# Query projection copy-out: order of the two ScalarE reads of bank_a, and the semaphore that releases q_tok and the bank

A Trainium2 kernel in raw Bass, reviewed for correctness before it was run.

## The reference

~~~python
import numpy as np
import jax
import jax.numpy as jnp
def _softmax(x, axis=-1):
    return jax.nn.softmax(x, axis=axis)
def _gelu(x):
    return jax.nn.gelu(x, approximate=True)
def _silu(x):
    return jax.nn.silu(x)
def _sigmoid(x):
    return jax.nn.sigmoid(x)
def _layernorm(x, axis=-1, eps=1e-05):
    m = jnp.mean(x, axis=axis, keepdims=True)
    v = jnp.var(x, axis=axis, keepdims=True)
    return (x - m) / jnp.sqrt(v + eps)
def _scatter_add(tgt, idx, src, axis=0):
    return tgt.at[idx].add(src)
def _segment_sum(src, seg, n):
    return jax.ops.segment_sum(src, seg, n)
kernel_name = 'mk_seq_preln_d1_jaxref_r8_2951e1'
def setup_inputs(seed: int=0):
    np.random.seed(seed)
    _w = jnp.asarray
    def _L0_attn_setup():
        import jax, jax.numpy as jnp
        import numpy as np
        DIM = 128
        HEADS = 16
        DIM_HEAD = 64
        SCALE = 16.0
        EPS = 1e-05
        def layernorm(x, g):
            mean = jnp.mean(x, axis=-1, keepdims=True)
            var = jnp.var(x, axis=-1, keepdims=True)
            return (x - mean) * jax.lax.rsqrt(var + EPS) * g
        def l2norm(t):
            return t / jnp.maximum(jnp.linalg.norm(t, axis=-1, keepdims=True), 1e-12)
        key = jax.random.key(seed)
        ks = jax.random.split(key, 5)
        inner = HEADS * DIM_HEAD
        x = jax.random.normal(ks[0], (2, 256, DIM), dtype=jnp.float32)
        Wq = jax.random.normal(ks[1], (inner, DIM), dtype=jnp.float32) * 0.02
        Wkv = jax.random.normal(ks[2], (2 * DIM_HEAD, DIM), dtype=jnp.float32) * 0.02
        Wout = jax.random.normal(ks[3], (DIM, inner), dtype=jnp.float32) * 0.02
        g1 = jnp.ones((DIM,), dtype=jnp.float32)
        g2 = jnp.ones((DIM,), dtype=jnp.float32)
        return {'x': x, 'g1': g1, 'Wq': Wq, 'Wkv': Wkv, 'Wout': Wout, 'g2': g2}
    _L0_attn_in = _L0_attn_setup()
    def _L0_ffn_setup():
        import jax, jax.numpy as jnp
        import numpy as np
        import math
        N_EXP = 8
        TOP_K = 2
        CAPACITY_FACTOR = 1.25
        def _capacity(num_tokens):
            cap = math.floor(TOP_K * CAPACITY_FACTOR * num_tokens / N_EXP)
            cap += cap % 2
            return int(cap)
        key = jax.random.key(seed)
        k1, k2, k3, k4 = jax.random.split(key, 4)
        B, C, d = (4, 128, 128)
        x = jax.random.normal(k1, (B, C, d), dtype=jnp.float32)
        w_g = jax.random.normal(k2, (d, N_EXP), dtype=jnp.float32) * 0.02
        c_fc = jax.random.normal(k3, (N_EXP, d, 4 * d), dtype=jnp.float32) * 0.02
        c_proj = jax.random.normal(k4, (N_EXP, 4 * d, d), dtype=jnp.float32) * 0.02
        return {'x': x, 'w_g': w_g, 'c_fc': c_fc, 'c_proj': c_proj}
    _L0_ffn_in = _L0_ffn_setup()
    _d = {'L0_attn_x': _L0_attn_in['x'], 'L0_attn_g1': _L0_attn_in['g1'], 'L0_attn_Wq': _L0_attn_in['Wq'], 'L0_attn_Wkv': _L0_attn_in['Wkv'], 'L0_attn_Wout': _L0_attn_in['Wout'], 'L0_attn_g2': _L0_attn_in['g2'], 'L0_ffn_w_g': _L0_ffn_in['w_g'], 'L0_ffn_c_fc': _L0_ffn_in['c_fc'], 'L0_ffn_c_proj': _L0_ffn_in['c_proj']}
    _x0 = _d['L0_attn_x']
    _d['L0_attn_x'] = jax.random.normal(jax.random.fold_in(jax.random.key(seed), 1), (8, 512, 128), dtype=_x0.dtype)
    del _x0
    return _d
def reference(L0_attn_x, L0_attn_g1, L0_attn_Wq, L0_attn_Wkv, L0_attn_Wout, L0_attn_g2, L0_ffn_w_g, L0_ffn_c_fc, L0_ffn_c_proj):
    def _L0_attn_ref(x, g1, Wq, Wkv, Wout, g2):
        import jax, jax.numpy as jnp
        import numpy as np
        DIM = 128
        HEADS = 16
        DIM_HEAD = 64
        SCALE = 16.0
        EPS = 1e-05
        def layernorm(x, g):
            mean = jnp.mean(x, axis=-1, keepdims=True)
            var = jnp.var(x, axis=-1, keepdims=True)
            return (x - mean) * jax.lax.rsqrt(var + EPS) * g
        def l2norm(t):
            return t / jnp.maximum(jnp.linalg.norm(t, axis=-1, keepdims=True), 1e-12)
        b, n, _ = x.shape
        xn = layernorm(x, g1)
        q = xn @ Wq.T
        kv = xn @ Wkv.T
        k, v = (kv[..., :DIM_HEAD], kv[..., DIM_HEAD:])
        q = q.reshape(b, n, HEADS, DIM_HEAD).transpose(0, 2, 1, 3)
        q = q * SCALE
        q, k = (l2norm(q), l2norm(k))
        srt = np.sqrt(SCALE).astype(np.float32)
        q, k = (q * srt, k * srt)
        sim = jnp.einsum('bhid,bjd->bhij', q, k)
        max_neg = -jnp.finfo(sim.dtype).max
        causal_mask = jnp.triu(jnp.ones((n, n), dtype=bool), 1)
        sim = jnp.where(causal_mask, max_neg, sim)
        attn = jax.nn.softmax(sim.astype(jnp.float32), axis=-1).astype(sim.dtype)
        out = jnp.einsum('bhij,bjd->bhid', attn, v)
        out = out.transpose(0, 2, 1, 3).reshape(b, n, HEADS * DIM_HEAD)
        out = out @ Wout.T
        return layernorm(out, g2)
    def _L0_ffn_ref(x, w_g, c_fc, c_proj):
        import jax, jax.numpy as jnp
        import numpy as np
        import math
        N_EXP = 8
        TOP_K = 2
        CAPACITY_FACTOR = 1.25
        def _capacity(num_tokens):
            cap = math.floor(TOP_K * CAPACITY_FACTOR * num_tokens / N_EXP)
            cap += cap % 2
            return int(cap)
        B, C, d = x.shape
        T = B * C
        cap = _capacity(T)
        xt = x.reshape(T, d)
        logits = xt @ w_g
        top_v, top_i = jax.lax.top_k(logits, TOP_K)
        full = jnp.full_like(logits, -jnp.inf)
        full = full.at[jnp.arange(T)[:, None], top_i].set(top_v)
        probs = jax.nn.softmax(full, axis=-1)
        exp_mask = jax.nn.one_hot(top_i, N_EXP, dtype=jnp.int32)
        exp_mask = jnp.transpose(exp_mask, (1, 0, 2))
        exp_rank = jnp.cumsum(exp_mask.reshape(TOP_K * T, N_EXP), axis=0) - 1
        exp_rank = exp_rank.reshape(TOP_K, T, N_EXP)
        exp_mask = exp_mask * (exp_rank < cap).astype(jnp.int32)
        exp_rank = jnp.sum(exp_mask * exp_rank, axis=-1)
        exp_weights = exp_mask.astype(x.dtype) * probs[None]
        rank_oh = jax.nn.one_hot(exp_rank, cap, dtype=x.dtype)
        cb_weight = jnp.einsum('kte,ktc->tec', exp_weights, rank_oh)
        sec_mask = (cb_weight != 0).astype(x.dtype)
        exp_batches = jnp.einsum('tec,td->ecd', sec_mask, xt)
        h = jax.nn.gelu(jnp.einsum('ecd,edf->ecf', exp_batches, c_fc), approximate=False)
        exp_out = jnp.einsum('ecf,efd->ecd', h, c_proj)
        out = cb_weight.reshape(T, N_EXP * cap) @ exp_out.reshape(N_EXP * cap, d)
        return out.reshape(B, C, d)
    x = L0_attn_x
    x = x + _L0_attn_ref(_layernorm(x, axis=-1), L0_attn_g1, L0_attn_Wq, L0_attn_Wkv, L0_attn_Wout, L0_attn_g2)
    x = x + _L0_ffn_ref(_layernorm(x, axis=-1), L0_ffn_w_g, L0_ffn_c_fc, L0_ffn_c_proj)
    return x
_drawn_inputs = setup_inputs
def setup_inputs(seed=0):
    import zlib
    import numpy as np
    out = dict(_drawn_inputs(seed))
    spreads = {'L0_attn_g1': (1.0, 0.2), 'L0_attn_g2': (1.0, 0.2)}
    factors = {}
    for name, (base, spread) in spreads.items():
        noise = np.random.default_rng([zlib.crc32(name.encode()), seed]).standard_normal(out[name].shape)
        drawn = base * np.exp(spread * noise) if base else spread * noise
        out[name] = jnp.asarray(drawn.astype(out[name].dtype))
    for name, factor in factors.items():
        out[name] = (out[name] * factor).astype(out[name].dtype)
    return out
~~~

## The kernel before

This version failed with a data race:

~~~text
RaceCondition: Single-core race (core 0)
READ(q_tok) without proper synchronization with prior op WRITE(q_tok) which is Activation instruction #8, but this READ is only synchronized with Activation instructions through #7.
Prior Instruction I-909 : ACT TensorCopy out=[dt.float32@q_tok_set+3072:[[4096, 128], [1, 512]]] in=[dt.float32@bank_a_set:[[512, 128], [1, 512]]]  update:S[q_copied]++1
Current Instruction I-176 :  PL TensorTensor out=[dt.float32@q_tok_set+3072:[[4096, 128], [1, 512]]] in=[dt.float32@q_tok_set+3072:[[4096, 128], [1, 512]], dt.float32@q_unit_set+24:[[64, 128], [1, 8], [0, 64]]] op=AluOpType.mult  update:S[q_normed]++1
~~~

Parts that the change does not touch are left out, as marked.

~~~python
from contextlib import ExitStack
import numpy as np
import concourse.bass as bass
from concourse import mybir
ALU = mybir.AluOpType
ACT = mybir.ActivationFunctionType
F32 = mybir.dt.float32
BF16 = mybir.dt.bfloat16
F32R = mybir.dt.float32r
U32 = mybir.dt.uint32
I32 = mybir.dt.int32
AX_X = mybir.AxisListType.X
P = 128
TOPK = 2
EPS = 1e-5
SCALE = 16.0
CAPACITY_FACTOR = 1.25
A_JOBS = {
    1: [["xnT"], ["kv"], ["q0"]],
    2: [["q1"], ["q2"], ["q3"]],
    3: [["q4"], ["q5"], ["q6"]],
    4: [["q7"], ["qT0"], ["qT1"]],
# ... lines 23 to 26 left out
Q_SUMS = {2: [0], 3: [1, 2, 3], 4: [4, 5, 6], 5: [7]}
Q_SCALES = {3: 0, 5: 1}
ROOT_STEPS = 10
def build(nc, x, g1, wqT, wkvT, woT, g2, w_g, c_fc, c_proj, out):
    B, N, D = x.shape
    NT = N // P
    T = B * N
    HD = wqT.shape[1]
    DH = wkvT.shape[1] // 2
    H = HD // DH
    PAIRS = H // 2
    E = w_g.shape[1]
    F = c_fc.shape[2]
    FC = F // P
    CAP = int(TOPK * CAPACITY_FACTOR * T / E)
    CAP += CAP % 2
    CT = CAP // P
    GT = 2
    GR = CT // GT
    ROW = D + 2
    FAR = 1.0e6
    TINY_Q = (1e-12 / SCALE) ** 2
    TINY_K = 1e-24
    PADS = 16
# ... lines 51 to 55 left out
    dispatch = nc.dram_tensor("dispatch", [E * CAP, ROW], F32, kind="Internal").ap()
    combine = nc.dram_tensor("combine", [TOPK * T, D], F32, kind="Internal").ap()
# ... lines 58 to 61 left out
    with ExitStack() as ctx:
        def sb(name, shape, dt=F32):
            return ctx.enter_context(nc.sbuf_tensor(name, shape, dt))
        def ps(name, shape, dt=F32):
            return ctx.enter_context(nc.psum_tensor(name, shape, dt))
        def sem(name):
            return ctx.enter_context(nc.semaphore(name))
# ... lines 69 to 91 left out
        xnT_hi = sb("xnT_hi", [P, N], F32R)
        xnT_lo = sb("xnT_lo", [P, N], F32R)
        kv_sb = sb("kv_sb", [P, NT, 2 * DH])
        k_sq = sb("k_sq", [P, NT, DH])
        k_ss = sb("k_ss", [P, NT])
        k_tmp = sb("k_tmp", [P, NT])
        k_rn = sb("k_rn", [P, NT])
        k_two = sb("k_two", [P, NT, 2, DH])
        q_tok = sb("q_tok", [P, NT, HD])
        q_sq = sb("q_sq", [P, 8, N])
        q_ss = sb("q_ss", [P, NT, 8])
        q_tmp = sb("q_tmp", [P, NT, 8])
        q_rn = sb("q_rn", [P, NT, 8])
        q_unit = sb("q_unit", [P, 2, NT, 8])
        kT_hi = sb("kT_hi", [P, N], F32R)
        kT_lo = sb("kT_lo", [P, N], F32R)
        qT = sb("qT", [P, PAIRS, 2, N], F32R)
        v_one = sb("v_one", [P, NT, DH + 1])
        probs = sb("probs", [P, 2, 2, 1280])
        rsum = sb("rsum", [P, 2, NT])
        o_tok = sb("o_tok", [P, 2, NT, 2 * DH])
        oT = sb("oT", [P, PAIRS, N])
        x_res = sb("x_res", [P, NT, D])
        y_tok = sb("y_tok", [P, NT, D])
        yn = sb("yn", [P, NT, D])
        x1_all = sb("x1_all", [P, B * NT, D])
        c_stats = sb("c_stats", [P, NT, 6])
        c_mv = sb("c_mv", [P, NT, 2])
        c_var = sb("c_var", [P, NT])
        c_tmp = sb("c_tmp", [P, NT])
        c_rstd = sb("c_rstd", [P, NT])
        rows = sb("rows", [P, NT, TOPK, ROW])
        x1T = sb("x1T", [P, N])
        logits = sb("logits", [P, NT, E])
        lg_rest = sb("lg_rest", [P, NT, E])
        eq = sb("eq", [P, NT, E])
        top = sb("top", [P, TOPK, NT])
        pick = sb("pick", [P, TOPK, NT])
        mask = sb("mask", [P, NT, TOPK, E], BF16)
        gap = sb("gap", [P, NT])
        gap_exp = sb("gap_exp", [P, NT])
        den = sb("den", [P, NT])
        w1 = sb("w1", [P, NT])
        count = sb("count", [P, TOPK, E])
        rank = sb("rank", [P, NT, TOPK, E])
        rank_sel = sb("rank_sel", [P, NT, TOPK])
        first_sel = sb("first_sel", [P, NT, E])
        first_cnt = sb("first_cnt", [P, NT])
        place = sb("place", [P, NT, TOPK])
        over = sb("over", [P, NT, TOPK])
        slot_f = sb("slot_f", [P, NT, TOPK])
        slot_u = sb("slot_u", [P, NT, TOPK], U32)
        fc_sb = [sb(f"fc_sb{u}", [P, F]) for u in range(2)]
        proj_sb = [sb(f"proj_sb{u}", [P, FC, D]) for u in range(2)]
        xt = [sb(f"xt{u}", [P, CT, ROW]) for u in range(2)]
        dest_u = [sb(f"dest_u{u}", [P, CT], U32) for u in range(2)]
        xtT = sb("xtT", [P, 2, GT * P])
        hT = sb("hT", [P, 2, FC, GT * P])
        y_sb = sb("y_sb", [P, 2, GT, D])
        hT_flat = hT[:].rearrange("p a c n -> p (a c n)")
        wq_in_sb = hT_flat[:, 0:HD]
        wkv_in_sb = hT_flat[:, HD:HD + 2 * DH]
        scores = [ps(f"scores{i}", [P, 2, 512]) for i in range(2)]
        pv = [ps(f"pv{i}", [P, 512]) for i in range(2)]
        bank_a = ps("bank_a", [P, 512])
        bank_c = ps("bank_c", [P, 512])
        pv_v = [t[:, 0:NT * (DH + 1)].rearrange("p (t d) -> p t d", t=NT) for t in pv]
        h_ps = [t[:].rearrange("p a (c n) -> p (a c) n", n=GT * P) for t in scores]
        (wq_in, wkv_in, wo_in, wg_in, g_in, init_done, x_loaded, xres_loaded,
         consts_ready, pool_const, memset_ready) = [sem(n) for n in (
            "wq_in", "wkv_in", "wo_in", "wg_in", "g_in", "init_done", "x_loaded", "xres_loaded",
            "consts_ready", "pool_const", "memset_ready")]
        (scores_ready, exp_done, masked, pv_ready, o_normed) = [sem(n) for n in (
            "scores_ready", "exp_done", "masked", "pv_ready", "o_normed")]
        (xn_once_ready, xn_ready, xnT_ps, xnT_hi_ready, xnT_ready, kv_ps, kv_out, q_ps, q_copied, q_squared,
         q_summed, q_root, q_normed, k_root, k_normed, kT_ps, kT_hi_ready, kT_ready, qT_ps, qT_hi_ready, qT_ready,
         v_ready, w_hi_ready, w_split) = [sem(n) for n in (
            "xn_once_ready", "xn_ready", "xnT_ps", "xnT_hi_ready", "xnT_ready", "kv_ps", "kv_out", "q_ps", "q_copied",
            "q_squared", "q_summed", "q_root", "q_normed", "k_root", "k_normed", "kT_ps", "kT_hi_ready", "kT_ready",
            "qT_ps", "qT_hi_ready", "qT_ready", "v_ready", "w_hi_ready", "w_split")]
        (oT_ps, oT_ready, y_ps, y_copied, y_normed, y_scaled, x1_ready, rows_ready, x1T_ps, x1T_ready, lg_ps,
         lg_ready, gap_ready, gap_exp_ready, mask_ready, rank_ps, rank_out, slots_ready, dispatched) = [sem(n) for n in (
            "oT_ps", "oT_ready", "y_ps", "y_copied", "y_normed", "y_scaled", "x1_ready", "rows_ready", "x1T_ps",
            "x1T_ready", "lg_ps", "lg_ready", "gap_ready", "gap_exp_ready", "mask_ready", "rank_ps", "rank_out",
            "slots_ready", "dispatched")]
        (ln_step, k_step, qn_step, rs_step, c_step, r_step, rank_step) = [sem(n) for n in (
            "ln_step", "k_step", "qn_step", "rs_step", "c_step", "r_step", "rank_step")]
        waits_apart = sem("waits_apart")
        w_loaded = [sem(f"w_loaded{u}") for u in range(2)]
        xt_loaded = [sem(f"xt_loaded{u}") for u in range(2)]
        (xtT_ps, xtT_ready, h_ready, gelu_done, y2_ps, y2_ready, dest_ready) = [sem(n) for n in (
            "xtT_ps", "xtT_ready", "h_ready", "gelu_done", "y2_ps", "y2_ready", "dest_ready")]
        sent = [sem(f"sent{i}") for i in range(2)]
        comb_loaded = [sem(f"comb_loaded{i}") for i in range(4)]
        (comb_sum, out_ready, stored) = [sem(n) for n in ("comb_sum", "out_ready", "stored")]
        block = ctx.enter_context(nc.Block())
        def past(n):
            return max(n, 0) if isinstance(n, int) else n
        def batches(eng, run):
            run(0, False, True)
            with eng.Fori(1, B - 1) as b:
                run(b, True, True)
            run(B - 1, True, False)
        def score_blocks(s):
            return {0: [(0, 0, 512, 0)], 1: [(1, 128, 384, 0), (3, 384, 128, 384)], 2: [(2, 256, 256, 0)]}[s]
        def prob_block(jt, it):
            return {0: it * P, 1: 512 + (it - 1) * P, 2: 1024 + (it - 2) * P, 3: 896}[jt]
        W_ITERS = E // 2
        GROUPS = 2 * GR
        def expert_pairs(eng, run):
            run(0)
            with eng.Fori(1, W_ITERS - 1) as m:
                run(m)
            run(W_ITERS - 1)
        comb_a = q_sq[:].rearrange("p a n -> p (a n)").rearrange("p (t d) -> p t d", d=D)
        comb_b = oT[:].rearrange("p a n -> p (a n)").rearrange("p (t d) -> p t d", d=D)
        @block.sync
        def _(sp):
            sp.dma_start(x_in[:], x_t[0]).then_inc(x_loaded, 16)
            sp.dma_start(wkv_in_sb, wkvT).then_inc(wkv_in, 16)
            sp.dma_start(wq_in_sb, wqT).then_inc(wq_in, 16)
            sp.dma_start(x_res[:], x_t[0]).then_inc(xres_loaded, 16)
            sp.dma_start(wo_sb[:], woT.rearrange("(c p) d -> p c d", p=P)).then_inc(wo_in, 16)
            sp.dma_start(wg_sb[:], w_g).then_inc(wg_in, 16)
            sp.wait_ge(memset_ready, 3)
            sp.dma_start(combine_init, zero_rows[:].unsqueeze(1).broadcast_to(
                [P, combine_init.shape[1], 4 * D])).then_inc(init_done, 16)
            def next_x(b):
                sp.wait_ge(xn_ready, past(b))
                sp.dma_start(x_in[:], x_t[b]).then_inc(x_loaded, 16)
            next_x(1)
            with sp.Fori(2, B) as b:
                next_x(b)
                sp.wait_ge(x1_ready, past(b - 1))
                sp.dma_start(x_res[:], x_t[b - 1]).then_inc(xres_loaded, 16)
            sp.wait_ge(x1_ready, past(B - 1))
            sp.dma_start(x_res[:], x_t[B - 1]).then_inc(xres_loaded, 16)
            def expert_loads(m, first):
                for u in range(2):
                    e = m * 2 + u
                    if not first:
                        sp.wait_ge(y2_ps, past(GROUPS * (m - 1) + GR * (u + 1)))
                    sp.dma_start(fc_sb[u][:], fc_t[e]).then_inc(w_loaded[u], 16)
                    sp.dma_start(proj_sb[u][:], proj_t[e]).then_inc(w_loaded[u], 16)
                    if first and u == 0:
                        sp.wait_ge(dispatched, PADS + 128 * B)
                    if not first:
                        sp.wait_ge(y2_ready, past(GROUPS * (m - 1) + GR * (u + 1)))
                    sp.dma_start(xt[u][:], dispatch_e[e]).then_inc(xt_loaded[u], 16)
            expert_loads(0, True)
            with sp.Fori(1, W_ITERS) as m:
                expert_loads(m, False)
# ... lines 244 to 255 left out
        def _(pool):
# ... lines 257 to 260 left out
            nc.gpsimd.memset(ones[:], 1.0).then_inc(pool_const, 1)
            nc.gpsimd.iota(e_down[:], pattern=[[0, NT], [-1, E]], base=E, channel_multiplier=0,
                           allow_small_or_imprecise_dtypes=True).then_inc(pool_const, 1)
            nc.gpsimd.iota(token_id[:], pattern=[[P, NT]], base=0, channel_multiplier=1,
                           allow_small_or_imprecise_dtypes=True).then_inc(pool_const, 1)
            pool.wait_ge(pool_const, 5)
            nc.gpsimd.affine_select(out=ident[:], in_=ident[:], compare_op=ALU.not_equal, fill=1.0, base=0,
                                    pattern=[[-1, P]], channel_multiplier=1).then_inc(consts_ready, 1)
            nc.gpsimd.affine_select(out=before[:], in_=before[:], compare_op=ALU.is_gt, fill=0.0, base=0,
                                    pattern=[[1, P]], channel_multiplier=-1).then_inc(consts_ready, 1)
            def q_scale(n, half, its):
                pool.wait_ge(q_root, 2 * n + half + 1)
                for it in its:
                    q = q_tok[:, it, half * 512:half * 512 + 512].rearrange("p (h d) -> p h d", d=DH)
                    nc.gpsimd.tensor_tensor(q, q, q_unit[:, half, it, :].unsqueeze(2).broadcast_to([P, 8, DH]),
                                            ALU.mult).then_inc(q_normed, 1)
            def causal(b, p, s):
                pool.wait_ge(exp_done, 24 * b + 3 * p + s + 1)
                pool.sem_inc(waits_apart, 1)
                for jt, i0, n, c in score_blocks(s):
                    v = probs[:, p % 2, :, 512 * s + c:512 * s + c + P]
                    last = nc.gpsimd.affine_select(out=v, in_=v, compare_op=ALU.is_ge, fill=0.0, base=0,
                                                   pattern=[[0, 2], [1, P]], channel_multiplier=-1)
                last.then_inc(masked, 1)
            def dispatch_rows(b):
                pool.wait_ge(slots_ready, b + 1)
                pool.wait_ge(dispatched, PADS + 128 * b)
                pool.sem_inc(waits_apart, 1)
                for k in (1, 0):
                    for it in range(NT):
                        pool.indirect_dma_start(
                            out=dispatch, out_offset=bass.IndirectOffsetOnAxis(ap=slot_u[:, it, k:k + 1], axis=0),
                            in_=rows[:, it, k, :], in_offset=None, bounds_check=E * CAP - 1,
                            oob_is_err=False).then_inc(dispatched, 16)
            pool.wait_ge(memset_ready, 4)
            pool.dma_start(dispatch_init, pad_rows[:].rearrange("p q r -> p (q r)").unsqueeze(1).broadcast_to(
                [P, dispatch_init.shape[1], 4 * ROW])).then_inc(dispatched, 16)
            for half in range(2):
                q_scale(0, half, range(NT))
            def run(b, has_prev, has_next):
                for p in range(PAIRS):
                    for s in range(3):
                        causal(b, p, s)
                        if has_next and p in Q_SCALES and s < 2:
                            q_scale(b + 1, Q_SCALES[p], range(2 * s, 2 * s + 2))
                    if p == 7 and has_prev:
                        dispatch_rows(b - 1)
            batches(pool, run)
            dispatch_rows(B - 1)
            pool.wait_ge(init_done, 16)
            def groups(m):
                for u in range(2):
                    pool.wait_ge(dest_ready, 2 * m + u + 1)
                    pool.sem_inc(waits_apart, 1)
                    for r in range(GR):
                        k = GR * u + r
                        pool.wait_ge(y2_ready, GROUPS * m + k + 1)
                        pool.sem_inc(waits_apart, 1)
                        for i in range(GT):
                            t = GT * r + i
                            pool.indirect_dma_start(
                                out=combine, out_offset=bass.IndirectOffsetOnAxis(ap=dest_u[u][:, t:t + 1], axis=0),
                                in_=y_sb[:, k % 2, i, :], in_offset=None, bounds_check=TOPK * T - 1,
                                oob_is_err=False).then_inc(sent[k % 2], 16)
            expert_pairs(pool, groups)
            for i in range(2):
                pool.wait_ge(sent[i], 16 * GT * W_ITERS * GR)
        @block.scalar
        def _(act):
            def q_copy(n, j):
                half, it = divmod(j, NT)
                act.wait_ge(q_ps, 8 * n + j + 1)
                act.wait_ge(qT_ps, past(8 * n))
                act.wait_ge(q_summed, past(8 * n))
                nc.scalar.activation(q_sq[:, j, :], bank_a[:], ACT.Square).then_inc(q_squared, 1)
                nc.scalar.copy(q_tok[:, it, half * 512:half * 512 + 512], bank_a[:]).then_inc(q_copied, 1)
            def qT_copy(n, p):
                act.wait_ge(qT_ps, 8 * n + p + 1)
                nc.scalar.copy(qT[0:DH, p, 0, :], bank_a[0:DH, :])
                nc.scalar.copy(qT[DH:P, p, 1, :], bank_a[DH:P, :]).then_inc(qT_hi_ready, 1)
            def oT_copy(b, p):
                act.wait_ge(oT_ps, 8 * b + p + 1)
                if p == 0:
                    act.wait_ge(y_ps, past(NT * b))
                nc.scalar.copy(oT[:, p, :], bank_c[:]).then_inc(oT_ready, 1)
            def jobs(n, p, place):
                for job in A_JOBS[p][place] if p in A_JOBS else []:
                    if job.startswith("qT"):
                        qT_copy(n, int(job[2:]))
                    elif job.startswith("q"):
                        q_copy(n, int(job[1:]))
            def exp(b, p, s):
                act.wait_ge(scores_ready, 24 * b + 3 * p + s + 1)
                act.wait_ge(pv_ready, past(16 * b + 2 * (p - 1)))
                n = (512, 512, 256)[s]
                c = 512 * s
                slot = (p + s) % 2
                nc.scalar.activation(probs[:, p % 2, :, c:c + n], scores[slot][:, :, 0:n], ACT.Exp,
                                     scale=SCALE).then_inc(exp_done, 1)
            def gap_exponential(b):
                act.wait_ge(gap_ready, b + 1)
                nc.scalar.activation(gap_exp[:], gap[:], ACT.Exp).then_inc(gap_exp_ready, 1)
            for j in range(8):
                q_copy(0, j)
            for p in range(PAIRS):
                qT_copy(0, p)
            def run(b, has_prev, has_next):
                for p in range(PAIRS):
                    exp(b, p, 0)
                    exp(b, p, 1)
                    if p < 2 and has_prev:
                        oT_copy(b - 1, p + 6)
                    if p >= 3:
                        oT_copy(b, 0 if p == 3 else p - 2)
                    if has_next:
                        jobs(b + 1, p, 0)
                    exp(b, p, 2)
                    if has_next:
                        jobs(b + 1, p, 1)
                    if p == 3:
                        oT_copy(b, 1)
                    if has_next:
                        jobs(b + 1, p, 2)
                    if p == 6 and has_prev:
                        gap_exponential(b - 1)
            batches(act, run)
            oT_copy(B - 1, 6)
            oT_copy(B - 1, 7)
            gap_exponential(B - 1)
            def groups(m):
                for k in range(GROUPS):
                    g = GROUPS * m + k
                    act.wait_ge(h_ready, g + 1)
                    act.wait_ge(y2_ps, past(g - 1))
                    nc.scalar.activation(hT[:, k % 2], h_ps[k % 2], ACT.Gelu).then_inc(gelu_done, 1)
            expert_pairs(act, groups)
        @block.tensor
        def _(pe):
            def scores_step(b, p, s):
                g = 24 * b + 3 * p + s
                pe.wait_ge(exp_done, past(g - 1))
                if s == 0:
                    pe.wait_ge(qT_ready, 8 * b + p + 1)
                    if p == 0:
                        pe.wait_ge(kT_ready, b + 1)
                slot = scores[(p + s) % 2]
                for jt, i0, n, c in score_blocks(s):
                    for k_part in (kT_hi, kT_lo):
                        for head in range(2):
                            last = nc.tensor.matmul(slot[:, head, c:c + n], k_part[:, jt * P:jt * P + P],
                                                    qT[:, p, head, i0:i0 + n], start=(k_part is kT_hi),
                                                    stop=(k_part is kT_lo))
                last.then_inc(scores_ready, 1)
            def values(b, p, head):
                h = 16 * b + 2 * p + head
                pe.wait_ge(o_normed, past(h - 1))
                pe.wait_ge(masked, 24 * b + 3 * p + 3)
                if p == 0:
                    pe.wait_ge(v_ready, b + 1)
                for it in range(NT):
                    for jt in range(it + 1):
                        c = prob_block(jt, it)
                        last = nc.tensor.matmul(pv_v[head][:, it, :], probs[:, p % 2, head, c:c + P],
                                                v_one[:, jt, :], start=(jt == 0), stop=(jt == it))
                last.then_inc(pv_ready, 1)
            def a_job(n, job):
                if job == "xnT":
                    pe.wait_ge(xn_ready, n + 1)
                    pe.wait_ge(qT_ready, past(8 * n))
                    for it in range(NT):
                        last = nc.tensor.transpose(bank_a[:, it * P:it * P + P], xn[:, it, :], ident[:])
                    last.then_inc(xnT_ps, 1)
                elif job == "kv":
                    pe.wait_ge(xnT_ready, n + 1)
                    for it in range(NT):
                        tile = slice(it * P, it * P + P)
                        nc.tensor.matmul(bank_a[:, tile], xnT_hi[:, tile], wkv_hi[:], start=True, stop=False)
                        nc.tensor.matmul(bank_a[:, tile], xnT_hi[:, tile], wkv_lo[:], start=False, stop=False)
                        last = nc.tensor.matmul(bank_a[:, tile], xnT_lo[:, tile], wkv_hi[:], start=False, stop=True)
                    last.then_inc(kv_ps, 1)
                elif job == "kT":
                    pe.wait_ge(k_normed, n + 1)
                    pe.wait_ge(qT_ready, 8 * n + 7)
                    for it in range(NT):
                        last = nc.tensor.transpose(bank_a[:, it * P:it * P + P],
                                                   k_two[:, it].rearrange("p a d -> p (a d)"), ident[:])
                    last.then_inc(kT_ps, 1)
                elif job.startswith("qT"):
                    p = int(job[2:])
                    pe.wait_ge(q_normed, 8 * n + (4 if p < 4 else 8))
                    if p == 0:
                        pe.wait_ge(q_copied, 8 * n + 8)
                    elif p == 7:
                        pe.wait_ge(kT_ready, n + 1)
                    else:
                        pe.wait_ge(qT_ready, 8 * n + p)
                    for it in range(NT):
                        last = nc.tensor.transpose(bank_a[:, it * P:it * P + P],
                                                   q_tok[:, it, p * P:p * P + P], ident[:])
                    last.then_inc(qT_ps, 1)
                else:
                    j = int(job[1:])
                    half, it = divmod(j, NT)
                    if j == 0:
                        pe.wait_ge(kv_out, n + 1)
                    else:
                        pe.wait_ge(q_copied, 8 * n + j)
                    tile, heads = slice(it * P, it * P + P), slice(half * 512, half * 512 + 512)
                    nc.tensor.matmul(bank_a[:], xnT_hi[:, tile], wq_hi[:, heads], start=True, stop=False)
                    nc.tensor.matmul(bank_a[:], xnT_hi[:, tile], wq_lo[:, heads], start=False, stop=False)
                    nc.tensor.matmul(bank_a[:], xnT_lo[:, tile], wq_hi[:, heads],
                                     start=False, stop=True).then_inc(q_ps, 1)
            def o_transposes(b, p, after=None):
                pe.wait_ge(o_normed, 16 * b + 2 * p + 2)
                pe.wait_ge(oT_ready, 8 * b + p)
                if after is not None:
                    pe.wait_ge(*after)
                for it in range(NT):
                    last = nc.tensor.transpose(bank_c[:, it * P:it * P + P], o_tok[:, p % 2, it, :], ident[:])
                last.then_inc(oT_ps, 1)
            def out_projection(b, it):
                pe.wait_ge(oT_ready, 8 * b + 8)
                if it > 0:
                    pe.wait_ge(y_copied, NT * b + it)
                for c in range(PAIRS):
                    last = nc.tensor.matmul(bank_c[:, 0:D], oT[:, c, it * P:it * P + P],
                                            wo_sb[:, c, :], start=(c == 0), stop=(c == PAIRS - 1))
                last.then_inc(y_ps, 1)
            def x1_transposes(b, last_batch):
                pe.wait_ge(rows_ready, b + 1)
                if not last_batch:
                    pe.wait_ge(oT_ready, 8 * (b + 1) + 4)
                for it in range(NT):
                    last = nc.tensor.transpose(bank_c[:, it * P:it * P + P], rows[:, it, 0, 0:D], ident[:])
                last.then_inc(x1T_ps, 1)
            def router(b, last_batch):
                pe.wait_ge(x1T_ready, b + 1)
                if not last_batch:
                    pe.wait_ge(oT_ready, 8 * (b + 1) + 5)
                for it in range(NT):
                    last = nc.tensor.matmul(bank_c[:, it * E:it * E + E], x1T[:, it * P:it * P + P],
                                            wg_sb[:], start=True, stop=True)
                last.then_inc(lg_ps, 1)
            def ranks(b, last_batch):
                pe.wait_ge(mask_ready, b + 1)
                if not last_batch:
                    pe.wait_ge(oT_ready, 8 * (b + 1) + 6)
                W2 = TOPK * E
                m = mask[:].rearrange("p t k e -> p t (k e)")
                for it in range(NT + 1):
                    for jt in range(min(it + 1, NT)):
                        last = nc.tensor.matmul(bank_c[:, it * W2:it * W2 + W2],
                                                before[:] if jt == it else ones[:], m[:, jt, :],
                                                start=(jt == 0), stop=(jt == min(it, NT - 1)))
                last.then_inc(rank_ps, 1)
            pe.wait_ge(consts_ready, 2)
            pe.wait_ge(w_split, 2)
            for job in ["xnT", "kv"] + [f"q{j}" for j in range(8)] + [f"qT{p}" for p in range(7)] + ["kT", "qT7"]:
                a_job(0, job)
            pe.wait_ge(wo_in, 16)
            pe.wait_ge(wg_in, 16)
            def run(b, has_prev, has_next):
                for p in range(PAIRS):
                    pb, pp = (b, p - 1) if p >= 1 else (b - 1, 7)
                    has_values = p >= 1 or has_prev
                    def jobs(place):
                        if has_next and p in A_JOBS:
                            for job in A_JOBS[p][place]:
                                a_job(b + 1, job)
                    scores_step(b, p, 0)
                    if p < 2 and has_prev:
                        o_transposes(b - 1, p + 6, (rank_out, b) if p == 0 else None)
                    if p == 2 and has_prev:
                        out_projection(b - 1, 0)
                    if p >= 3:
                        o_pair = 0 if p == 3 else p - 2
                        after = {3: (y_copied, NT * b), 6: (x1T_ready, b), 7: (lg_ready, b)}.get(p)
                        o_transposes(b, o_pair, after if has_prev else None)
                    scores_step(b, p, 1)
                    if has_values:
                        values(pb, pp, 0)
# ... lines 542 to 571 left out
            ranks(b, True)
            banks = [bank_a, bank_c]
            def transposes(m, k):
                u, r = divmod(k, GR)
# ... lines 576 to 621 left out
        def _(dve):
# ... lines 623 to 633 left out
            MOMENT_STEPS = 3 + ROOT_STEPS
# ... lines 635 to 652 left out
            def input_norms(n):
                dve.wait_ge(x_loaded, 16 * (n + 1))
                dve.wait_ge(xnT_ps, past(n))
                moments(x_in, ln_stats, ln_mv, ln_var, ln_rstd, ln_tmp, ln_step, 2 * MOMENT_STEPS * n)
                normalise(x_in, lambda it: xn_once[:, it, :], ln_mv, ln_rstd, xn_once_ready)
                dve.wait_ge(xn_once_ready, n + 1)
                moments(xn_once, ln_stats, ln_mv, ln_var, ln_rstd, ln_tmp, ln_step, 2 * MOMENT_STEPS * n + MOMENT_STEPS)
                normalise(xn_once, lambda it: xn[:, it, :], ln_mv, ln_rstd, xn_ready)
            K_STEPS = 3 + ROOT_STEPS
            def a_job(n, job):
                if job == "xnT":
                    dve.wait_ge(xnT_ps, n + 1)
                    dve.wait_ge(q_ps, past(8 * n))
                    v.tensor_scalar(xnT_hi[:], bank_a[:], g1_col[:, 0:1], None, ALU.mult).then_inc(xnT_hi_ready, 1)
                    dve.wait_ge(xnT_hi_ready, n + 1)
                    v.scalar_tensor_tensor(out=xnT_lo[:], in0=bank_a[:], scalar=g1_col[:, 0:1],
                                           in1=xnT_hi[:].bitcast(F32), op0=ALU.mult,
                                           op1=ALU.subtract).then_inc(xnT_ready, 1)
                elif job == "kv":
                    dve.wait_ge(kv_ps, n + 1)
                    dve.wait_ge(kT_ps, past(n))
                    v.tensor_copy(kv_sb[:].rearrange("p t d -> p (t d)"), bank_a[:]).then_inc(kv_out, 1)
                    dve.wait_ge(kv_out, n + 1)
                    v.tensor_tensor(k_sq[:], kv_sb[:, :, 0:DH], kv_sb[:, :, 0:DH], ALU.mult).then_inc(k_step, 1)
                    dve.wait_ge(k_step, K_STEPS * n + 1)
# ... lines 678 to 686 left out
                elif job == "kT":
                    dve.wait_ge(kT_ps, n + 1)
                    dve.wait_ge(scores_ready, past(24 * n))
                    v.tensor_copy(kT_hi[:], bank_a[:]).then_inc(kT_hi_ready, 1)
                    dve.wait_ge(kT_hi_ready, n + 1)
                    v.tensor_tensor(kT_lo[:], bank_a[:], kT_hi[:].bitcast(F32), ALU.subtract).then_inc(kT_ready, 1)
                elif job.startswith("qT"):
                    p = int(job[2:])
                    dve.wait_ge(qT_hi_ready, 8 * n + p + 1)
                    v.tensor_tensor(qT[DH:P, p, 0, :], bank_a[0:DH, :], qT[0:DH, p, 0, :].bitcast(F32), ALU.subtract)
                    v.tensor_tensor(qT[0:DH, p, 1, :], bank_a[DH:P, :], qT[DH:P, p, 1, :].bitcast(F32),
                                    ALU.subtract).then_inc(qT_ready, 1)
            Q_STEPS = 1 + ROOT_STEPS
            def q_sums(n, js):
                for j in js:
                    dve.wait_ge(q_squared, 8 * n + j + 1)
                    v.tensor_reduce(q_ss[:, j % NT, :], q_sq[:, j, :].rearrange("p (h d) -> p h d", d=DH),
                                    AX_X, ALU.add).then_inc(q_summed, 1)
                if js and js[-1] % NT == NT - 1:
                    half = js[-1] // NT
                    at = Q_STEPS * (2 * n + half)
                    dve.wait_ge(q_summed, 8 * n + NT * (half + 1))
                    v.tensor_scalar(q_ss[:], q_ss[:], TINY_Q, None, ALU.max).then_inc(qn_step, 1)
                    dve.wait_ge(qn_step, at + 1)
                    flat = [a[:].rearrange("p t h -> p (t h)") for a in (q_ss, q_rn, q_tmp)]
                    inverse_root(*flat, qn_step, at + 1)
                    dve.wait_ge(q_normed, past(8 * n - 4 + NT * half))
                    v.tensor_copy(q_unit[:, half], q_rn[:]).then_inc(q_root, 1)
            def values_in(b):
                dve.wait_ge(pv_ready, past(16 * b))
# ... lines 717 to 728 left out
            C_STEPS = 2 * MOMENT_STEPS
# ... lines 730 to 898 left out
            slots(b)
            banks = [bank_a, bank_c]
            def xtT_copy(m, k):
                g = GROUPS * m + k
# ... lines 903 to 946 left out
def kernel(L0_attn_x, L0_attn_g1, L0_attn_Wq, L0_attn_Wkv, L0_attn_Wout, L0_attn_g2, L0_ffn_w_g, L0_ffn_c_fc,
# ... lines 948 to 962 left out
    args = [nc.dram_tensor(n, a.shape, mybir.dt.from_np(a.dtype), kind="ExternalInput").ap() for n, a in arrays.items()]
    out = nc.dram_tensor("out", arrays["x"].shape, F32, kind="ExternalOutput").ap()
# ... lines 965 to 968 left out
~~~

## The change

The ScalarE step that empties each query projection out of PSUM now writes the raw block into `q_tok` first and its squares into `q_sq` second. One increment of `q_squared`, on the second instruction, stands for both. DVE's norm sums already wait on `q_squared`, so GpSimd's scaling of `q_tok` is ordered behind the copy through `q_root`. TensorE uses the same semaphore to learn that `bank_a` is free, and `q_copied` goes away.

~~~diff
--- before.py
+++ after.py
@@ -162,12 +162,12 @@
             "wq_in", "wkv_in", "wo_in", "wg_in", "g_in", "init_done", "x_loaded", "xres_loaded",
             "consts_ready", "pool_const", "memset_ready")]
         (scores_ready, exp_done, masked, pv_ready, o_normed) = [sem(n) for n in (
             "scores_ready", "exp_done", "masked", "pv_ready", "o_normed")]
-        (xn_once_ready, xn_ready, xnT_ps, xnT_hi_ready, xnT_ready, kv_ps, kv_out, q_ps, q_copied, q_squared,
+        (xn_once_ready, xn_ready, xnT_ps, xnT_hi_ready, xnT_ready, kv_ps, kv_out, q_ps, q_squared,
          q_summed, q_root, q_normed, k_root, k_normed, kT_ps, kT_hi_ready, kT_ready, qT_ps, qT_hi_ready, qT_ready,
          v_ready, w_hi_ready, w_split) = [sem(n) for n in (
-            "xn_once_ready", "xn_ready", "xnT_ps", "xnT_hi_ready", "xnT_ready", "kv_ps", "kv_out", "q_ps", "q_copied",
+            "xn_once_ready", "xn_ready", "xnT_ps", "xnT_hi_ready", "xnT_ready", "kv_ps", "kv_out", "q_ps",
             "q_squared", "q_summed", "q_root", "q_normed", "k_root", "k_normed", "kT_ps", "kT_hi_ready", "kT_ready",
             "qT_ps", "qT_hi_ready", "qT_ready", "v_ready", "w_hi_ready", "w_split")]
         (oT_ps, oT_ready, y_ps, y_copied, y_normed, y_scaled, x1_ready, rows_ready, x1T_ps, x1T_ready, lg_ps,
          lg_ready, gap_ready, gap_exp_ready, mask_ready, rank_ps, rank_out, slots_ready, dispatched) = [sem(n) for n in (
@@ -331,10 +331,10 @@
                 half, it = divmod(j, NT)
                 act.wait_ge(q_ps, 8 * n + j + 1)
                 act.wait_ge(qT_ps, past(8 * n))
                 act.wait_ge(q_summed, past(8 * n))
+                nc.scalar.copy(q_tok[:, it, half * 512:half * 512 + 512], bank_a[:])
                 nc.scalar.activation(q_sq[:, j, :], bank_a[:], ACT.Square).then_inc(q_squared, 1)
-                nc.scalar.copy(q_tok[:, it, half * 512:half * 512 + 512], bank_a[:]).then_inc(q_copied, 1)
             def qT_copy(n, p):
                 act.wait_ge(qT_ps, 8 * n + p + 1)
                 nc.scalar.copy(qT[0:DH, p, 0, :], bank_a[0:DH, :])
                 nc.scalar.copy(qT[DH:P, p, 1, :], bank_a[DH:P, :]).then_inc(qT_hi_ready, 1)
@@ -448,9 +448,9 @@
                 elif job.startswith("qT"):
                     p = int(job[2:])
                     pe.wait_ge(q_normed, 8 * n + (4 if p < 4 else 8))
                     if p == 0:
-                        pe.wait_ge(q_copied, 8 * n + 8)
+                        pe.wait_ge(q_squared, 8 * n + 8)
                     elif p == 7:
                         pe.wait_ge(kT_ready, n + 1)
                     else:
                         pe.wait_ge(qT_ready, 8 * n + p)
@@ -463,9 +463,9 @@
                     half, it = divmod(j, NT)
                     if j == 0:
                         pe.wait_ge(kv_out, n + 1)
                     else:
-                        pe.wait_ge(q_copied, 8 * n + j)
+                        pe.wait_ge(q_squared, 8 * n + j)
                     tile, heads = slice(it * P, it * P + P), slice(half * 512, half * 512 + 512)
                     nc.tensor.matmul(bank_a[:], xnT_hi[:, tile], wq_hi[:, heads], start=True, stop=False)
                     nc.tensor.matmul(bank_a[:], xnT_hi[:, tile], wq_lo[:, heads], start=False, stop=False)
                     nc.tensor.matmul(bank_a[:], xnT_lo[:, tile], wq_hi[:, heads],
~~~

## The check

The check is the build for the chip, then a run in the instruction-level simulator with its race detector on. The run must end, and the outputs must be finite and agree with the reference within bounds. The ways it can end:

A. it passes
B. a data race: two accesses to the same memory (SBUF, PSUM or DRAM) that nothing orders, a PSUM bank conflict among them
C. a semaphore race: a wait that different increments can meet, or an increment or clear that is not ordered with a wait and can change what the wait sees
D. deadlock or hang: instructions wait on each other for ever, whether the build finds the cycle, the simulator stops, or the run times out
E. NaN or inf turns up in an output or on the way
F. wrong values: finite, but they differ from the reference by more than the check allows
G. a read of memory that was never written or still holds another tile's data, or an access out of bounds
H. the build refuses the kernel: no space, an operand or instruction that the hardware rules do not allow, or a check of the builder such as low-precision accumulation
I. the chip stops the program with an error

## The review, before the run

**The old race, replayed.** ScalarE ran Square j then copy j, so for j=3 Square was #7 and the copy #8. DVE's `dve.wait_ge(q_squared, 8 * n + j + 1)` covered #7 only, and Pool's `q_root` wait inherited that. The report names `q_tok_set+3072`, which is `it=3`, half 0. Blocks 0 to 2 were covered because the next Square followed their copy.

Now copy 3 is #7 and Square 3 is #8, and Square carries the increment. The chain is Square 3, `q_squared`=4, the DVE reduce, `q_root`=1, then Pool's multiply. The report's phrase "through #7" shows that a wait on one ScalarE instruction covers the earlier ones. `qT_copy` relies on the same thing, with two copies and one increment. For half 1, j=7 is covered by `q_squared`=8 in the same way.

**bank_a.** TensorE writes block j after `pe.wait_ge(q_squared, 8 * n + j)`. Increment j follows both ScalarE reads of block j-1, so neither read overlaps the next matmul. Block 0 still waits on `kv_out`. `qT0` waits for `8 * n + 8`, after both reads of block 7. Transposes `qT1` to `qT6` and `kT` wait on `qT_ready`, whose DVE producer waited on `qT_hi_ready`; `qT7` waits on `kT_ready`. `xnT` of the next batch waits for `qT_ready` at 8n. No PSUM conflict found.

**q_tok reuse.** `act.wait_ge(qT_ps, past(8 * n))` holds the copy until all eight transposes of the earlier batch are done. Those waited on `q_normed`, so Pool's in-place write is covered too. ScalarE filling half 1 while Pool scales half 0 touches disjoint columns.

**q_sq reuse.** `act.wait_ge(q_summed, past(8 * n))` covers the earlier batch's reduces. It guards both instructions, since it precedes both.

**q_unit reuse.** `past(8 * n - 4 + NT * half)` gives 8n-4 for half 0 and 8n for half 1. These are the counts after the same half of the previous batch. Pool adds 4 per half, so they match.

**Counts.** `q_squared` rises 8 per batch, from ScalarE only, and is never cleared. PE waits 8n+1 to 8n+8 and DVE waits 8n+1 to 8n+8. The counts never exceed what has been produced.

**Names.** `q_copied` is gone from both the target tuple and the string list. Each now has 23 entries in the same order, so no handle is shifted. No visible use remains. A use in an elided line would be a NameError, but the visible owners of `q_tok` and the query phase of `bank_a` are all converted.

**Deadlock.** The increment that frees `bank_a` is still on ScalarE's second instruction, so PE sees the same release point. DVE's sum starts one instruction later, and nothing before that Square waits on the sum of the same block. In the loop, q1 to q3 run at p=2, their sums at p=3, Pool's half 0 at p=3, and `qT0` at p=4. Half 1 is summed and scaled at p=5.

**Other hazards checked.** `kT_hi` is overwritten only after `scores_ready` reaches 24n. ScalarE rewrites a `qT` pair after an exp that waited for that pair's earlier scores. Accumulation groups sharing a bank run one after another, so a later start does not break an open sum. Numerics do not change: the copy and the square read the same PSUM values.

**Least trusted place.** The earlier run stopped in the prologue, so the steady loop with Pool's interleaved `q_scale` has not been shown clean in this form. The elided DVE order at p=5 matters: `q_sums` of j=7 must precede any transpose job that needs `q_normed` at 8n+8. Nothing visible contradicts that.

Chances: A 0.75, B 0.10, C 0.02, D 0.05, E 0.01, F 0.04, G 0.01, H 0.02, I 0.00.

Forecast: A

## The result

The version passed the check.

## Why

**The reported race.** In the version before, each `q_copy` put Square on ScalarE first and the copy second. Counted from the prologue's j=0, j=3 gives Square #7 and copy #8. The address `q_tok_set+3072` agrees: a `q_tok` row is 4 × 1024 elements, so 3072 is `it`=3, half 0.

DVE's norm chain waited on `q_squared`, which stood for #7, and Pool's `pool.wait_ge(q_root, 2 * n + half + 1)` inherited only that. Nothing on Pool's path waited for #8.

After the change the copy is #7 and Square, with `.then_inc(q_squared, 1)`, is #8. The fourth increment of `q_squared` now stands behind the copy. It passes through `dve.wait_ge(q_squared, 8 * n + j + 1)`, `q_summed` and `q_root` to Pool's multiply. No wait was added on Pool. The two runs decide this: the earlier one stopped at this pair and this one passed.

**Why only the last block of a half was exposed.** Copies 0 to 2 each lay ahead of a later Square whose increment the chain needed. Copy 3 had no such successor before Pool's wait. The same gap existed at j=7 for half 1, and the new order closes both.

**`bank_a`.** `q_copied` was also the semaphore that let TensorE reuse the bank. Its replacement, `pe.wait_ge(q_squared, 8 * n + j)`, is safe because the increment sits on the second of the two reads. With the old order it would have let the matmul write the bank while the copy was still reading it. Likewise, an increment moved to the copy in the new order would have released TensorE before Square had read the bank, and DVE before `q_sq` was written. Neither variant was run.

**`q_tok` and `q_sq` across batches.** `act.wait_ge(qT_ps, past(8 * n))` and `act.wait_ge(q_summed, past(8 * n))` precede both ScalarE instructions, so swapping them weakens neither. The first covers the earlier batch's transposes and, through their wait on `q_normed`, Pool's in-place scaling.

**Counts.** Each `q_copy` raises `q_squared` by one, eight per batch, the rate at which `q_copied` rose. The TensorE thresholds `8 * n + j` and `8 * n + 8` therefore carry over unchanged. A second increment per block would have released TensorE early.

**Removal of the semaphore.** The name left both the target tuple and the string list at the same place, so 23 handles meet 23 names in the same order. Dropping it from one side only would have broken the unpacking. Had the two sides been out of order, handles would only carry the wrong labels. With the name gone, a TensorE wait left on `q_copied` would have been a NameError; with the name kept and nobody incrementing it, the wait would have hung.

**What is not settled.** Between the two versions the order of the ScalarE pair, the increment and the two TensorE waits changed together, and no run separates them. A Pool wait on `q_copied` should also have closed the race, but it was not run. Part of the DVE order inside the batch loop is left out, so its freedom from deadlock rests on the pass.

## On a chip

The fix assumes that the copy's bytes have landed in `q_tok` when the following Square's increment fires. The Trainium skill's "PSUM — Partial Sum Buffer" page says that ScalarE's queue is strict FIFO and that engine-attached increments fire on instruction completion, which supports this without saying outright that an earlier instruction's writes land first, and no chip measurement of a two-instruction ScalarE pair feeding GpSimd is shown. The simulator pass shows only that its model and race detector accept the order.

## The review in hindsight

The forecast was right. The deciding step was replaying the reported numbers under both orders: "Now copy 3 is #7 and Square 3 is #8, and Square carries the increment." That tied the repair to the very instruction the detector had named and extended it to j=7.

The second useful step was treating the removed semaphore as having a second job. The review checked that `q_squared` now comes after both reads of `bank_a` before accepting it as TensorE's release.

It was also fair to keep some doubt on the steady loop, since the earlier run stopped in the prologue and the DVE order there is left out. The pass resolves that doubt; no visible line settles the DVE order. The review has no flaw that touches the outcome. Its line that half 1 is summed at p=5 is inexact, since `Q_SUMS` puts j=4 to 6 under 4 and only j=7 under 5; its remark that "The counts never exceed what has been produced" is loosely put, and means that every threshold is one the increments reach.

## What to carry to other kernels

When one compute engine runs two instructions per step and another engine learns of both through one increment, check that the increment sits no earlier than the last instruction whose data or buffer the waiter depends on, directly or through a chain. This does not carry over in general to DMAs, which need not complete in the order of issue. Check the last step of each group first, because earlier steps can be covered by accident by the next step's increment. When a semaphore is dropped, list every job it did, release of a PSUM bank included, and show that its replacement fires no earlier and at the same rate.
